# A change to a kernel

A Trainium2 kernel in raw Bass. Each change is traced through the code before it is run; then its result is given, and at the end why.

## The inputs

The reference program's inputs, by name, type and shape:

~~~text
L0_attn_a_x: float32 [4, 512, 128]
L0_attn_a_W1: float32 [128, 256]
L0_attn_a_b1: float32 [256]
L0_attn_a_W2: float32 [128, 256]
L0_attn_a_b2: float32 [256]
L0_attn_a_conv_w: float32 [256, 4]
L0_attn_a_conv_b: float32 [256]
L0_attn_a_A_log: float32 [256, 16]
L0_attn_a_x_proj_w: float32 [256, 96]
L0_attn_a_dt_proj_w: float32 [64, 256]
L0_attn_a_dt_proj_b: float32 [256]
L0_attn_a_D_skip: float32 [256]
L0_attn_a_Wo: float32 [256, 128]
L0_attn_a_bo: float32 [128]
L0_attn_b_Wqkv: float32 [384, 128]
L0_attn_b_bqkv: float32 [384]
L0_attn_b_Wd: float32 [128, 128]
L0_attn_b_bd: float32 [128]
L0_ffn_ln1_g: float32 [128]
L0_ffn_ln1_b: float32 [128]
L0_ffn_ln2_g: float32 [128]
L0_ffn_ln2_b: float32 [128]
L0_ffn_wq: float32 [128, 128]
L0_ffn_bq: float32 [128]
L0_ffn_wk: float32 [128, 128]
L0_ffn_bk: float32 [128]
L0_ffn_wv: float32 [128, 128]
L0_ffn_bv: float32 [128]
L0_ffn_wo: float32 [128, 128]
L0_ffn_bo: float32 [128]
L0_ffn_gate_w: float32 [128, 8]
L0_ffn_gate_b: float32 [8]
L0_ffn_w1: float32 [8, 128, 512]
L0_ffn_b1: float32 [8, 512]
L0_ffn_w2: float32 [8, 512, 128]
L0_ffn_b2: float32 [8, 128]
~~~

## The kernel

This version passes the check below. Parts that the changes do not touch are left out, as marked.

~~~python
from contextlib import ExitStack, contextmanager
from itertools import zip_longest
import numpy as np
import concourse.bass as bass
import concourse.mybir as mybir
F32 = mybir.dt.float32
U32 = mybir.dt.uint32
BF16 = mybir.dt.bfloat16
ALU = mybir.AluOpType
ACT = mybir.ActivationFunctionType
AX = mybir.AxisListType
P = 128
B, S, H = 4, 512, 128
T = B * S
TPB = S // P
# ... lines 16 to 771 left out
def ffn_phase(core, nc, tag, stores=False):
# ... lines 773 to 775 left out
    with ExitStack() as ctx:
# ... lines 777 to 926 left out
        with nc.Block() as block:
# ... lines 928 to 1005 left out
            def _(sp):
                def store_parts(b):
                    for j in range(PARTS):
                        sp.wait_ge(s["split"], (b - 1) * SPLIT_OPS + 2 * j + 1)
                        for i, scr in enumerate((q_scr[b, j], k_scr[b, :, j])):
                            sp.dma_start(scr.rearrange("d h s -> h d s"), part[:, i, j, :]).then_inc(s["parts_stored"], 16)
                    sp.wait_ge(s["parts_stored"], 16 * 2 * PARTS * b)
# ... lines 1013 to 1033 left out
                for b in range(B):
                    shifts(b, 0)
                    shifts(b, 1)
                    if b + 1 < B:
                        store_parts(b + 1)
# ... lines 1039 to 1668 left out
def delta_phase(core, nc):
    x_sb, w = core.x, core.w
    q_scr, k_scr = core.q_scr, core.k_scr
    with ExitStack() as ctx:
# ... lines 1673 to 1767 left out
                    [(second, g) for g in {6: (0, 1), 7: (2, 3), 8: (4, 5), 9: (6, 7)}.get(h, ())])
            if in_program(second) and second % TPB == 1:
                return [(second, g) for g in {6: (0, 1), 7: (2, 3), 8: (4, 5), 9: (6, 7)}.get(h, ())]
            if in_program(second) and second % TPB >= 2 and h <= 9:
                start = (0, 1, 2, 4, 6, 8, 10, 12, 14, 15, 16)
                return [(second, g) for g in range(start[h], start[h + 1])]
            return []
        def maxima_done(n, h):
            first, second = n + 3, n + 4
            if in_program(first) and first % TPB == 0 and h == 6:
                return first
            if in_program(second) and second % TPB == 1 and h == 10:
                return second
            if in_program(second) and second % TPB >= 2 and h == 10:
                return second
            return None
        def block_sums_in(n, h):
            first, second = n + 2, n + 3
            if second == 0:
                return [(0, 2 * (h - 11)), (0, 2 * (h - 11) + 1)] if h in (11, 12) else []
            if first == 0:
                return [(1, 2 * (h - 8)), (1, 2 * (h - 8) + 1)] if h in (8, 9) else []
            if in_program(first) and first % TPB == 0 and h < 2:
                return [(first, h + 2)]
            if in_program(second) and second % TPB == 0 and h >= 12:
                return [(second, h - 12)]
            if in_program(second) and second % TPB and h in (8, 9, 12, 13):
                return [(second, (8, 9, 12, 13).index(h))]
            return []
        def mt_in(n, h):
            hooks = MT_HOOKS_FIRST if n == -1 else MT_HOOKS
            return hooks.index(h) if in_program(n + 1) and h in hooks else None
        def scores_in(n, h):
            m = n + 3
            if not in_program(m):
                return []
            t = m % TPB
            if m == 0:
                return [2 * (h - 9), 2 * (h - 9) + 1] if h in (9, 10) else []
            if t == 0:
                return [h - 10] if 10 <= h else []
            if m == 2:
                return list(range(2 * (h - 4), min(2 * (h - 3), GROUPS_OF[t]))) if h >= 4 else []
            each = t if t != 2 else 2
            return list(range(each * (h - 2), min(each * (h - 1), GROUPS_OF[t]))) if h >= 2 else []
        def own_scores_end(m):
            return next((m - 3, h) for h in range(HOOKS) if DIAG_GROUPS - 1 in scores_in(m - 3, h))
        def hooks_after(place, more):
            return place[0] + (place[1] + more) // HOOKS, (place[1] + more) % HOOKS
        def gathered_at(m, r):
            return own_scores_end(m) if m == 0 else hooks_after(own_scores_end(m), 1 + r)
        def blocks_turned_at(m):
            return (-3, 13) if m == 0 else hooks_after(own_scores_end(m), 1 + SPANS)
        def inverse_turned_at(m):
            return (-1, 2) if m == 0 else (m - 1, 4)
        def spread_out_at(m, r):
            return (-1, 2) if m == 0 else (m - 1, 5 + r)
        def values_at(b):
            return (1 - LEAD, 2) if b == 0 else (TPB * b - LEAD - ahead(b), 13)
        def sums_at(m):
            return (-2, 10) if m == 1 else (m - 2, 0)
        def turned_sums_at(m):
            return (-2, 12) if m == 1 else (m - 2, 2)
        def spread_at(m):
            return {0: (-3, 13), 1: (-2, 13)}.get(m, (m - 2, 3))
        def own_sum_at(m):
            return {0: (-3, 13), 1: (-2, 12)}.get(m, (m - 2, 0 if m % TPB else 1))
        def inverted_at(m):
            return {0: (-2, 1), 1: (-1, 1)}.get(m, (m - 2, 4))
        def batch_at(place, n, h):
            return next((b for b in range(B) if place(b) == (n, h)), None)
        def tile_at(place, n, h):
            return next((m for m in (n + 2, n + 3) if in_program(m) and place(m) == (n, h)), None)
        def later_tile_at(place, n, h):
            m = tile_at(place, n, h)
            return m if m is not None and m % TPB else None
        def quarters_at(place, n, h):
            return [(m, r) for m in range(n + 1, n + 4) if in_program(m) for r in range(SPANS) if place(m, r) == (n, h)]
        def block_work_at(place, n, h):
            return next((m for m in range(n + 1, n + 4) if in_program(m) and place(m) == (n, h)), None)
# ... lines 1848 to 1854 stand in the diff
            b = goes_on(n, lead)
            return b if b != B else None
        act_place, dve_place = {}, {}
        def act_use(kind, n, i=0):
            act_place[kind, n, i] = len(act_place)
        def dve_use(kind, n, i=0):
            dve_place[kind, n, i] = len(dve_place)
        for n in range(-LEAD, TILES_N):
            if n >= 1:
                dve_use("output", n - 1)
            for h in range(HOOKS):
                if later_tile_at(turned_sums_at, n, h) is not None:
                    dve_use("turned_sums", later_tile_at(turned_sums_at, n, h))
                if starts_in(n, 4) is not None and h == 7:
                    dve_use("own", starts_in(n, 4))
                if tile_at(inverted_at, n, h) is not None:
                    dve_use("sums_by_block", tile_at(inverted_at, n, h))
                if maxima_done(n, h - 1) is not None:
                    act_use("shifts", maxima_done(n, h - 1))
                for m, hd in maxima_in(n, h):
                    dve_use("maximum", m, hd)
                if batch_at(values_at, n, h) is not None:
                    dve_use("values", batch_at(values_at, n, h))
                for i in scores_in(n, h):
                    act_use("score", n + 3, i)
                if mt_in(n, h) is not None:
                    act_use("mt", n + 1, mt_in(n, h))
                if later_tile_at(sums_at, n, h) is not None:
                    act_use("sums", later_tile_at(sums_at, n, h))
                if goes_on(n, LEAD) is not None and h == 12:
                    act_use("hT", goes_on(n, LEAD))
                if goes_on(n, 5) is not None and h in (0, 1):
                    act_use("qk", goes_on(n, 5), h)
        dve_use("output", TILES_N - 1)
        def in_act(kind, n, i=0):
            return act_place[kind, n, i] + 1
        def in_dve(kind, n, i=0):
            return dve_place[kind, n, i] + 1
        def act_bank(kind, n, i=0):
            return ps[:, TO_ACT[act_place[kind, n, i] % 2], :]
        def dve_bank(kind, n, i=0):
            return ps[:, TO_DVE[dve_place[kind, n, i] % 3], :]
        def all_scores(n):
            return in_act("score", n, GROUPS_OF[n % TPB] - 1)
        def own_block_scores(n):
            return in_act("score", n, DIAG_GROUPS - 1)
        def all_mt(n):
            return in_act("mt", n, len(MT_HOOKS) - 1)
        def all_maxima(n):
            return in_dve("maximum", n, NH // heads_at_once(n) - 1)
        def previous_later(n):
            return n - 1 if (n - 1) % TPB else n - 2
        with nc.Block() as block:
            @block.gpsimd
            def _(pool):
                def inverse_root(b):
                    pool.wait_ge(s["ln_var"], b + 1)
                    nc.gpsimd.tensor_tensor(rstd[:, :], var_eps[:, :], core.minus_half[:, 0:TPB],
                                            ALU.pow).then_inc(s["ln_rstd"], 1)
                def output_bias(b):
                    tiles = slice(b * TPB, (b + 1) * TPB)
                    pool.wait_ge(s["ln_done"], b + 1)
                    nc.gpsimd.tensor_tensor(x_sb[:, tiles, :], x_sb[:, tiles, :],
                                            row(core, "d_bd").unsqueeze(1).to_broadcast([P, TPB, H]),
                                            ALU.add).then_inc(s["bias_out"], 1)
                def inverse_block(n):
                    done = BLK_STEPS * n
                    pool.wait_ge(s["dve_out"], in_dve("sums_by_block", n))
                    pool.wait_ge(s["e_in"], n + 1)
                    nc.gpsimd.tensor_tensor(xT_blk[:, :, :], e_blk[:, :, :],
                                            zi_blk[:, :].unsqueeze(1).to_broadcast([P, BLK, BLK]),
                                            ALU.mult).then_inc(s["blk_step"], 1)
                    for j in range(1, BLK - 1):
                        rest_cols = BLK - 1 - j
                        pool.wait_ge(s["blk_step"], done + 2 * j - 1)
                        nc.gpsimd.tensor_tensor(prod[:, 0:j, 0:rest_cols],
                                                xT_blk[:, 0:j, j:j + 1].to_broadcast([P, j, rest_cols]),
                                                xT_blk[:, j:j + 1, j + 1:BLK].to_broadcast([P, j, rest_cols]),
                                                ALU.mult).then_inc(s["blk_step"], 1)
                        pool.wait_ge(s["blk_step"], done + 2 * j)
                        nc.gpsimd.tensor_tensor(xT_blk[:, 0:j, j + 1:BLK], xT_blk[:, 0:j, j + 1:BLK], prod[:, 0:j, 0:rest_cols],
                                                ALU.add).then_inc(s["blk_step"], 1)
                    pool.wait_ge(s["blk_step"], done + 2 * BLK - 3)
                    nc.gpsimd.tensor_tensor(xT_blk[:, :, :], xT_blk[:, :, :], unit_blk[:, :, :], ALU.add).then_inc(s["blk_step"], 1)
                    pool.wait_ge(s["blk_step"], done + 2 * BLK - 2)
                    pool.wait_ge(s["z_half"], n + 1)
                    if n >= 1:
                        pool.wait_ge(s["xz_turned"], n)
                    nc.gpsimd.tensor_tensor(xz[:, :, :, :].rearrange("p i a c -> p a c i"),
                                            xT_blk[:, :, :].unsqueeze(1).to_broadcast([P, 2, BLK, BLK]),
                                            z_half[:, :, :].unsqueeze(3).to_broadcast([P, 2, BLK, BLK]),
                                            ALU.mult).then_inc(s["blk_step"], 1)
                for n in range(-LEAD, TILES_N):
                    if goes_on(n, LEAD) is not None:
                        inverse_root(goes_on(n, LEAD))
                    if n == 1 - LEAD:
                        for i in range(2):
                            pool.wait_ge(split_of(i), SPLIT_OPS)
                        nc.gpsimd.memset(xT[:, :, :, :], 0.0).then_inc(s["zero_set"], 1)
                        nc.gpsimd.memset(a_all[:, :, :], 0.0).then_inc(s["zero_set"], 1)
                    if n == -2:
                        pool.wait_ge(s["set"], 4)
                    if in_program(n + 2):
                        inverse_block(n + 2)
                    if starts_in(n, LEAD) is not None:
                        output_bias(starts_in(n, LEAD))
            @block.sync
            def _(sp):
                def store_parts(b):
                    for j in range(PARTS):
                        for i, scr in enumerate((q_scr[b, j], k_scr[b, :, j])):
                            sp.wait_ge(split_of(i), b * SPLIT_OPS + 2 * j + 1)
                            sp.dma_start(scr.rearrange("d h s -> h d s"), part[:, i, j, :]).then_inc(s["parts_stored"], 16)
                def first_queries():
                    sp.wait_ge(s["parts_stored"], 16 * 2 * PARTS)
                    sp.wait_ge(s["pad_in"], 32)
                    for piece, cols in enumerate(FIRST_COLS[:2]):
                        for i in range(PARTS):
                            sp.dma_start(q_op[i:QK_ROWS:PARTS, :, cols], query_columns(q_scr[0, :, :, :, cols])).then_inc(
                                s[f"first_in{piece}"], 16)
                def operands(b, g):
                    sp.wait_ge(s["parts_stored"], 16 * 2 * PARTS * (b + 1))
                    sp.wait_ge(s["act_ps"], in_act("score", b * TPB - 1, DIAG_GROUPS + (g + 1) * GROUP - 1))
                    heads = slice(g * GROUP, (g + 1) * GROUP)
                    sp.dma_start(q_op[0:QK_ROWS, heads, :], query_rows(q_scr[b, :, :, heads, :])).then_inc(
                        s[f"op_in{g}"], 16)
                    for i in range(PARTS):
                        sp.dma_start(k_op[rows_of_part(i), heads, :], key_rows(k_scr[b, :, :, heads, :])).then_inc(
                            s[f"op_in{g}"], 16)
                def shifts(n):
                    t = n % TPB
                    sp.wait_ge(s["act_out"], in_act("shifts", n))
                    sp.dma_start(q_op[shift_rows, :, rows_of(t)], max_part[:, :]).then_inc(shift_in(n), 16)
                for i, op in enumerate((q_op, k_op)):
                    sp.dma_start(op[P // 2:P, :, :], core.dram["pad"][i].rearrange("j (h s) -> j h s", h=NH)).then_inc(
                        s["pad_in"], 16)
                for n in range(-LEAD, TILES_N):
# ... lines 1992 to 2002 stand in the diff
                sp.wait_ge(s["parts_stored"], 16 * 2 * PARTS * (B + 1))
            @block.scalar
            def _(act):
                def turned_in(b):
                    act.wait_ge(s["act_ps"], in_act("hT", b))
                    if b >= 1:
                        act.wait_ge(s["split_q"], SPLIT_OPS * b)
                    if b < B:
                        nc.scalar.copy(hT, act_bank("hT", b)).then_inc(s["act_out"], 1)
                    else:
                        nc.scalar.activation(hT, act_bank("hT", b), ACT.Identity, bias=vec(core, "ln1_b"),
                                             scale=vec(core, "ln1_g")).then_inc(s["act_out"], 1)
                def biased(b, i):
                    act.wait_ge(s["act_ps"], in_act("qk", b, i))
                    if b >= 1:
                        act.wait_ge(split_of(i), SPLIT_OPS * (b - 1) + 2)
                    nc.scalar.activation(qk[:, i, :], act_bank("qk", b, i), ACT.Identity,
                                         bias=vec(core, (("dbq", "dbk") if b < B else ("bq", "bk"))[i])).then_inc(
                                             s["act_out"], 1)
                def split_cast(b, j, i):
                    done = b * SPLIT_OPS
                    if j == 0:
                        if b < B:
                            act.wait_ge(s["rot3"], 2 * b + i + 1)
                        else:
                            act.wait_ge(s["act_out"], in_act("qk", b, i))
                        act.wait_ge(s["parts_stored"], 16 * 2 * PARTS * b)
                    else:
                        act.wait_ge(split_of(i), done + 2 * j)
                    nc.scalar.copy(part[:, i, j, :], (rest if j else qk)[:, i, :]).then_inc(split_of(i), 1)
                def first_keys():
                    act.wait_ge(s["parts_stored"], 16 * 2 * PARTS)
                    act.wait_ge(s["pad_in"], 32)
                    for piece, cols in enumerate(FIRST_COLS):
                        for i in range(PARTS):
                            act.dma_start(k_op[rows_of_part(i), :, cols], key_rows(k_scr[0, :, :, :, cols])).then_inc(
                                s[f"first_in{piece}"], 16)
                        if piece == 2:
                            for i in range(PARTS):
                                act.dma_start(q_op[i:QK_ROWS:PARTS, :, cols], query_columns(q_scr[0, :, :, :, cols])).then_inc(
                                    s[f"first_in{piece}"], 16)
                def own_exponential(n):
                    act.wait_ge(s["diff_out"], n + 1)
                    if n >= 4:
                        act.wait_ge(s["z_out"], n - 3)
                    nc.scalar.activation(eii[:, n % 4, :], diff[:, :], ACT.Exp, scale=SCALE).then_inc(s["eii_out"], 1)
                def exponential(n, i):
                    b, t = bt(n)
                    if i == 0 and n >= 3:
                        act.wait_ge(s["act_ps"], all_mt(n - 3))
                    if i == DIAG_GROUPS and b >= 1:
                        act.wait_ge(s["g_ps"], later_tiles(n - TPB))
                    act.wait_ge(s["act_ps"], in_act("score", n, i))
                    bank = act_bank("score", n, i)
                    if i < DIAG_GROUPS:
                        nc.scalar.activation(e_nat[:, n % 3, i * GROUP:(i + 1) * GROUP, :].rearrange("p h j -> p (h j)"), bank,
                                             ACT.Exp, scale=SCALE).then_inc(s["act_out"], 1)
                    else:
                        heads = NH // OFF_GROUPS[t]
                        g = i - DIAG_GROUPS
                        nc.scalar.activation(e_off[t][:, g * heads:(g + 1) * heads, :, :].rearrange("p h j i -> p (h j i)"),
                                             bank[:, 0:heads * t * P], ACT.Exp, scale=SCALE).then_inc(s["act_out"], 1)
                def gathered(n, r):
                    own = slice(r * SPAN, (r + 1) * SPAN)
                    if r == 0:
                        act.wait_ge(s["act_out"], own_block_scores(n))
                        if n >= 1:
                            act.wait_ge(s["diag_turned"], n)
                    nc.scalar.copy(diag[own, :, :, :].rearrange("p j a h -> p a h j"),
                                   e_nat[own, n % 3, :, own].rearrange("p h (a j) -> p a h j", a=2)).then_inc(s["diag_out"], 1)
                def spread_out(n, r):
                    own = slice(r * SPAN, (r + 1) * SPAN)
                    if r == 0:
                        act.wait_ge(s["xz_turned"], n + 1)
                        if n == 0:
                            act.wait_ge(s["zero_set"], 1)
                        if n >= 2:
                            act.wait_ge(s["at_ps"], (HOPS + 1) * (n - 2) + 1)
                            act.wait_ge(s["act_ps"], all_mt(n - 2))
                    nc.scalar.copy(xT[own, n % 2, :, own].rearrange("p h (a i) -> p a h i", a=2),
# ... lines 2083 to 2098 left out
                def beside(n, h):
# ... lines 2100 to 2111 left out
                    if goes_on(n, 4) is not None:
                        for j, i in CASTS_AT.get(h, ()):
                            split_cast(goes_on(n, 4), j, i)
# ... lines 2115 to 2119 left out
                    if goes_on(n, LEAD) is not None and h == 12:
                        turned_in(goes_on(n, LEAD))
                    if goes_on(n, 5) is not None and h in (0, 1):
                        biased(goes_on(n, 5), h)
# ... lines 2124 to 2146 left out
            def _(dve):
# ... lines 2148 to 2296 left out
                def beside(n, h):
# ... lines 2298 to 2336 left out
                    b = goes_on(n, LEAD)
# ... lines 2338 to 2352 left out
                    b = goes_on(n, 4)
# ... lines 2354 to 2395 left out
            def _(pe):
# ... lines 2397 to 2502 left out
                def beside(n, h):
# ... lines 2504 to 2526 left out
                    if goes_on(n, LEAD) is not None and h == 12:
                        turn_in(goes_on(n, LEAD))
# ... lines 2529 to 2532 left out
                    if goes_on(n, 5) is not None and h in (0, 1):
                        project(goes_on(n, 5), h)
# ... lines 2535 to 2677 left out
~~~

## The check

Each version is built for the chip and then run in the instruction-level simulator with its race detector on. The run must end, and the outputs must be finite and agree with the reference within bounds. A version can fail by a data race, a semaphore race, a deadlock, NaN or inf, wrong values, a read of memory that it has not written, or a refusal by the build. The simulator fills memory that was never written with NaN and refuses most reads of bytes that still belong to an earlier tile.

## Change 1, to the kernel above

~~~diff
--- before.py
+++ after.py
@@ -1848,7 +1848,7 @@
         def begins_early(n):
             return in_program(n) and n % TPB >= 2
         def ahead(b):
-            return (0, 1, 3, 4, 4)[b]
+            return (0, 0, 2, 4, 4)[b]
         def goes_on(n, lead):
             return next((b for b in range(B + 1) if TPB * b - lead - ahead(b) == n), None)
         def starts_in(n, lead):
@@ -1992,11 +1992,13 @@
                     if in_program(n + 3) and (n + 3) % TPB == 0:
                         shifts(n + 3)
                     if in_program(n + 4) and n >= 0 and n % TPB == 0:
+                        if goes_on(n, 4) == (n + 4) // TPB:
+                            store_parts((n + 4) // TPB)
                         for g in range(GROUPS):
                             operands((n + 4) // TPB, g)
                     if in_program(n + 4) and (n + 4) % TPB != 0:
                         shifts(n + 4)
-                    if goes_on(n, 4) is not None:
+                    if goes_on(n, 4) is not None and n != 0:
                         store_parts(goes_on(n, 4))
                     if n == -4:
                         first_queries()
~~~

### Trace

1. Inventory.
- Hunk 1: `ahead(b)` goes from `(0, 1, 3, 4, 4)` to `(0, 0, 2, 4, 4)`. It is read by `goes_on`, `starts_in` and `values_at`. It therefore moves layer norm, `hT`, `qk`, casts, stores, "own", values, `inverse_root` and `output_bias` for batches 1 and 2.
- Hunk 2: on the sync queue, `store_parts((n + 4) // TPB)` is added before `operands`, under `goes_on(n, 4) == (n + 4) // TPB`.
- Hunk 3: the later `store_parts` gets `n != 0`.

2. Placement with TPB = 4, from `TPB * b - lead - ahead(b) == n`.
- lead 4 (casts, stores, own): old -4, -1, 1, 4, 8; new -4, 0, 2, 4, 8.
- lead 5 (`qk`): old -5, -2, 0, 3, 7; new -5, -1, 1, 3, 7.
- LEAD's value is in lines left out. `hT` comes before `qk` at h 0, so LEAD is at least 6. The old wait `split_q >= SPLIT_OPS * 2` for `hT` of batch 2, at n = 5 - LEAD, needs the casts at n = -1, so LEAD is at most 6.
- lead 6: old -6, -3, -1, 2, 6; new -6, -2, 0, 2, 6.

3. Is each batch stored exactly once? `operands` runs at n = 0, 4, 8 for batches 1, 2, 3.
- n=0: `goes_on` is 1 and (0+4)//4 is 1, so batch 1 is stored first, and `n != 0` stops the second store.
- n=4: 3 against 2, so the late branch stores 3.
- n=8: 4 against 3, so it stores 4.
- Batch 0 is stored at -4 and batch 2 at 2, both late.
That gives five stores in order, and the final `16 * 2 * PARTS * (B + 1)` is met.

4. Does `operands(1, g)` hang? It waits for `parts_stored` at two batches. In the old position the store would follow that wait on the same queue and never issue; the added branch puts it in front. The other wait is tile 3's scores, made at n=0 by `scores_in` (m = n + 3). They need `shifts(3)`, issued on this queue at n=-1. `store_parts(1)` waits for `split_of(i)` at SPLIT_OPS + 2j + 1, fed by the casts of n=0. No printed wait of those casts needs a later sync DMA: `parts_stored` at one batch comes from n=-4.

5. Are the operands of batch 1 now late? Scores of tile 4 come at n=1, h >= 10, and its maxima end at (1, 6). Their reader on TensorE is left out, but any wait on `op_in` at n=1 leads back only to n=0 work. Batch 0 has the same distance: casts at -4, maxima done at (-3, 6). The place is late, not circular.

6. Do `hT`, `qk` and `part` keep their overwrite guards?
- `turned_in(2)` at (0, 12) waits for both splits of batches 0 and 1; batch 1's casts are at n=0. The old pair was -1 and -1.
- `turned_in(3)` at (2, 12) needs batch 2's casts, now also n=2, so the slack falls from one round to that same relation.
- `biased(2, i)` at n=1 waits for SPLIT_OPS + 2, produced at n=0. `biased(3, i)` at n=3 needs n=2.
- `split_cast(2, 0, i)` waits for batch 1's stores (sync n=0), and batch 3's at n=4 waits for stores issued at n=2 after `shifts(6)`, whose act use is at (2, 11).
These guards count batches, so they stay exact. CASTS_AT itself is left out.

7. Could counts and banks disagree? `act_place` and `dve_place` are rebuilt from the same functions, and bank and count both come from them. A new meeting: `qk` at (1, 0) beside `sums` of tile 3, as (0, 0) met tile 2. At n=-1, h 0 and 1, no tile 2 score exists, because m = 2 starts at h 4. The order of the hidden branches cannot be seen in full.

8. GpSimd at n=-2: `inverse_root(1)` now stands before `inverse_block(0)`. It waits for `ln_var` 2, from VectorE at n=-2. The block's consumer, `inverse_turned_at(0)`, is (-1, 2), and nothing placed in n=-2 needs the finished block. `output_bias(1)` follows and keeps its `ln_done` wait. At n=0, `inverse_root(2)` precedes `inverse_block(2)`, due at (1, 4); the same shape already ran at n=2 for batch 3. No cycle appears.

9. "own" for batch 1 at (0, 7) still precedes tile 4's maxima end at (1, 6). Values of batches 1 and 2 move to (-2, 13) and (0, 13), before tiles 4 and 8. Later writes leave earlier readers more room.

10. Is any `parts_stored` wait ambiguous? Store 2 follows `operands(1)` on the queue, so the count at that wait is only batches 0 and 1, and full multiples are awaited. That accords with the Trainium skill's DMA page, where only the full increment means the data has landed.

11. Weighing: a pass is forecast. The riskiest access is the `q_scr` and `k_scr` read in `operands(1, g)` right after the stores of the same round, closed by `sp.wait_ge(s["parts_stored"], 16 * 2 * PARTS * (b + 1))`. The remaining doubt is a cycle in hidden hook code at n = -2 or 0.

Verdict before the run: it passes the check (chance of passing: 84 in 100).

### Result

The version passed the check.

## Why change 1 passed

A near version deadlocked:

~~~text
DeadlockException: Deadlock detected!
simulate(): machine quiescent with 53 timeline(s) still parked — deadlock:
  core 0 I-11028: parked on SemWait { wait: SyncWait { sync_type: semaphore, id: 117, ant_name: Some("d_first_in0"), wait_mode: sem_ge_imm, wait_value: Some(96), wait_reg: None }, receive_overhead_ns: 29 }
  core 0 I-1
~~~

From that version to this one:

~~~diff
--- before.py
+++ after.py
@@ -1999,5 +1999,5 @@
                     if in_program(n + 4) and (n + 4) % TPB != 0:
                         shifts(n + 4)
-                    if goes_on(n, 4) is not None and n % TPB:
+                    if goes_on(n, 4) is not None and n != 0:
                         store_parts(goes_on(n, 4))
                     if n == -4:
~~~

The easiest place to break is the split of `store_parts` over two branches: each batch must be stored once, ahead of whatever waits for it. With `(0, 0, 2, 4, 4)`, `goes_on(n, 4)` gives batches 0 to 4 at n = -4, 0, 2, 4, 8. The early branch takes only batch 1 at n=0, in front of `operands(1, g)`, whose wait needs two batches in `parts_stored`. `if goes_on(n, 4) is not None and n != 0` leaves the other four to the late branch and skips only the one already made.

The near version had `n % TPB` there. That is zero at n = -4, 4 and 8, so batches 0, 3 and 4 were never stored; the early branch did not take them either, since `n >= 0` excludes -4 and the batch numbers differ at 4 and 8. At n=-4 `first_queries()` then waits for `16 * 2 * PARTS` on `parts_stored`, which nothing earlier raises, and the sync queue stops. Its transfers to `first_in0` never issue. The message's wait of 96 on `d_first_in0` is likely TensorE's wait for six transfers, three of queries and three of keys (PARTS = 3, inferred); that waiter's code is left out.

The deciding rule comes from the code: an in-order queue cannot pass a wait whose only producer is missing or stands behind it.

The trace in hindsight. The forecast was right. Step 3 decided it: it ran the new condition at n = -4, 0, 2, 4 and 8 and found each batch stored exactly once. Step 4 gave the other half, the store in front of the wait for two batches. One label in step 1 is false: "Hunk 3"; the diff has two hunks, and the second holds both store edits. Step 6 is also wrong that `turned_in(2)` waits for both splits: its printed wait is `act.wait_ge(s["split_q"], SPLIT_OPS * b)`, on the query split alone. The placements and the other printed waits in steps 2 to 10 recount correctly. Steps 5, 6 and 7 leaned on left-out TensorE waits, `CASTS_AT` and hidden branch order. The pass settles the doubt about a cycle at n = -2 or 0 in the simulator; no chip run is shown (not run).

To carry over. When a producer call is moved for one loop trip and the old call gets an excluding condition, evaluate both conditions at every trip that produces, negative ones included, and check that each item is produced once and ahead of the wait that needs it.
